# A change to a kernel

A Trainium2 kernel in raw Bass. Each change is traced through the code before it is run; then its result is given, and at the end why.

## The inputs

From the reference program:

~~~python
kernel_name = 'mk_seq_preln_d4_jaxref_r8_d91d40'
~~~

The reference program's inputs, by name, type and shape:

~~~text
L0_attn_x: float32 [4, 512, 128]
L0_attn_w_qkv: float32 [384, 128]
L0_attn_w_o: float32 [128, 128]
L0_ffn_q_node_w: float32 [15, 128]
L0_ffn_q_node_b: float32 [15]
L0_ffn_q_w1: float32 [16, 128, 64]
L0_ffn_q_b1: float32 [16, 64]
L0_ffn_q_w2: float32 [16, 64, 128]
L0_ffn_q_b2: float32 [16, 128]
L0_ffn_k_node_w: float32 [15, 128]
L0_ffn_k_node_b: float32 [15]
L0_ffn_k_w1: float32 [16, 128, 64]
L0_ffn_k_b1: float32 [16, 64]
L0_ffn_k_w2: float32 [16, 64, 128]
L0_ffn_k_b2: float32 [16, 128]
L0_ffn_v_node_w: float32 [15, 128]
L0_ffn_v_node_b: float32 [15]
L0_ffn_v_w1: float32 [16, 128, 64]
L0_ffn_v_b1: float32 [16, 64]
L0_ffn_v_w2: float32 [16, 64, 128]
L0_ffn_v_b2: float32 [16, 128]
L1_attn_Wq: float32 [128, 128]
L1_attn_Wk: float32 [128, 128]
L1_attn_Wv: float32 [128, 128]
L1_attn_Wout: float32 [128, 128]
L1_attn_bout: float32 [128]
L1_ffn_router_w: float32 [128, 16]
L1_ffn_router_b: float32 [16]
L1_ffn_w_gate: float32 [16, 128, 176]
L1_ffn_w_up: float32 [16, 128, 176]
L1_ffn_w_down: float32 [16, 176, 128]
L1_ffn_sw_gate: float32 [128, 176]
L1_ffn_sw_up: float32 [128, 176]
L1_ffn_sw_down: float32 [176, 128]
L2_attn_in_proj_w: float32 [256, 128]
L2_attn_conv_w: float32 [128, 1, 4]
L2_attn_conv_b: float32 [128]
L2_attn_x_proj_w: float32 [33, 128]
L2_attn_dt_proj_w: float32 [128, 1]
L2_attn_dt_proj_b: float32 [128]
L2_attn_A_log: float32 [128, 16]
L2_attn_out_proj_w: float32 [128, 128]
L2_ffn_Wg: float32 [128, 8]
L2_ffn_W1: float32 [8, 128, 256]
L2_ffn_W2: float32 [8, 128, 256]
L2_ffn_W3: float32 [8, 256, 128]
L3_attn_W_in: float32 [128, 128]
L3_attn_b_in: float32 [128]
L3_attn_W_gx: float32 [128, 128]
L3_attn_b_gx: float32 [128]
L3_attn_W_ga: float32 [128, 128]
L3_attn_b_ga: float32 [128]
L3_attn_a_param: float32 [128]
L3_attn_W_out: float32 [128, 128]
L3_attn_b_out: float32 [128]
L3_ffn_weight: float32 [8, 128, 128]
L3_ffn_bias: float32 [8, 128]
L3_ffn_router_weight: float32 [8, 128]
L3_ffn_router_bias: float32 [8]
~~~

## The kernel

This version passes the check below. Parts that the changes do not touch are left out, as marked.

~~~python
from contextlib import ExitStack
import numpy as np
import concourse.bass as bass
from concourse import mybir
F32 = mybir.dt.float32
BF16 = mybir.dt.bfloat16
U32 = mybir.dt.uint32
ALU = mybir.AluOpType
ACT = mybir.ActivationFunctionType
AX = mybir.AxisListType
P = 128
D = 128
NB, S = 4, 512
# ... lines 14 to 34 left out
NSTATE, DCONV = 16, 4
# ... lines 36 to 67 left out
    before = np.triu(np.ones((P, P), np.float32), 1)
# ... lines 69 to 74 left out
def build(nc, a, out):
    with ExitStack() as ctx:
# ... lines 77 to 80 left out
        def sem(name):
            if name not in held:
                held[name] = ctx.enter_context(nc.semaphore(name))
            return held[name]
# ... lines 85 to 88 left out
        sumrow, before, iota = sb("sumrow", [P, 4]), sb("before", [P, P], BF16), sb("iota", [P, 16])
# ... lines 90 to 122 left out
        a_neg = sb("a_neg", [P, NSTATE])
# ... lines 124 to 145 left out
        part_r, part_b = view(14336, S)[0:2 * NSTATE], view(14848, S // 2, BF16)[0:2 * NSTATE]
# ... lines 147 to 149 left out
        probsT0 = view(6656, TT * S).rearrange("p (k s) -> p k s", k=TT)
        gates = view(8704, S // 2, BF16)
        leaf = view(8960, S)
        token_sum, value_sum, attn0 = (sb(n, [P, NB]) for n in ("token_sum", "value_sum", "attn0"))
        expT = view(0, 4096).rearrange("p (r j s) -> p r j s", r=2, j=4)
        qparts = view(9856, 768, BF16).rearrange("p (i s) -> p i s", i=PARTS)
        kparts = view(10624, 768, BF16).rearrange("p (i s) -> p i s", i=PARTS)
        qrem, krem = view(11392, S), view(11904, S)
        vT1, vtok = view(6656, S), view(7168, S).rearrange("p (t h d) -> p t h d", t=TT, h=HEADS)
        headmax = view(7680, 2 * TT * 4).rearrange("p (r t j) -> p r t j", r=2, t=TT)
        maxrem = view(7712, 2 * TT * 4).rearrange("p (r t j) -> p r t j", r=2, t=TT)
        maxparts = view(7744, TT * PARTS * 4, BF16).rearrange("p (r t i j) -> p r t i j", r=2, t=TT, i=PARTS)
        sum_inv = view(7792, TT * 4).rearrange("p (t j) -> p t j", t=TT)
        max_rows = view(7808, S, BF16).rearrange("p (r s) -> p r s", r=2)
        head_raw, head_out = view(8320, S), view(8832, S)
        inv_rows = view(9344, S).rearrange("p (t j c) -> p t j c", t=TT, j=4)
        gact0 = view(0, 2 * S).rearrange("p (r s) -> p r s", r=2)
        prod0 = view(2048, 2 * S).rearrange("p (r s) -> p r s", r=2)
        hid0 = view(4096, 2 * S).rearrange("p (r s) -> p r s", r=2)
        def by_expert(at):
            return view(at, NT * E1).rearrange("p (t e) -> p t e", t=NT)
        def by_choice(n, dt=F32):
            return view(5632 + n * K1 * NT, K1 * NT, dt).rearrange("p (k t) -> p k t", k=K1)
        prob1, first1, second1, place_first, place_second = (by_expert(4096 + 256 * n) for n in range(5))
        top1 = view(5376, NT * 8).rearrange("p (t k) -> p t k", t=NT)
        top1_at = view(5504, NT * 8, U32).rearrange("p (t k) -> p t k", t=NT)
        expert_at, place, beyond, base, scatter_f, gather_f, pair_weight = (by_choice(n) for n in range(7))
        scatter_at, gather_at = by_choice(7, U32), by_choice(8, U32)
        peak1, sum1, sum1_inv = (view(5920 + NT * n, NT) for n in range(3))
        chosen1 = view(6016, NT * E1 // 2, BF16).rearrange("p (t e) -> p t e", t=NT)
        h_rows = view(6208, NT * D).rearrange("p (t d) -> p t d", t=NT)
        gathered = view(6208, 2 * NT * D).rearrange("p (t k d) -> p t k d", t=NT, k=K1)
        shared_act0, shared_act1, shared_hid0, shared_hid1 = (view(8256 + S * n, S) for n in range(4))
        x_in = view(10304, 2 * PT * D).rearrange("p (r t d) -> p r t d", r=2, t=PT)
        xT_in = view(11584, 2 * P).rearrange("p (r t) -> p r t", r=2)
        gate_act = view(11840, 2 * F1).rearrange("p (r f) -> p r f", r=2)
        hid_rows = view(12192, 4 * P).rearrange("p (r f) -> p r f", r=2)
        hidT = view(0, 4 * P).rearrange("p (r f t) -> p r f t", r=2, f=2)
        y_rows = view(512, 2 * PT * D).rearrange("p (r t d) -> p r t d", r=2, t=PT)
        zeros = view(10240, 2560)
        def batches(at):
            return view(at, NB * S).rearrange("p (b s) -> p b s", b=NB)
        def ring(at, n):
# ... lines 193 to 200 stand in the diff
        weight_parts = view(6208, NT * KSTACK // 2, BF16).rearrange("p (t n) -> p t n", t=NT)
        sel3 = batches(8192)
        RP = 4
        picked = ring(512, RP)
        q_bounce = nc.dram_tensor("q_bounce", [HEADS, PARTS, DH, S], BF16, kind="Internal").ap()
        k_bounce = nc.dram_tensor("k_bounce", [HEADS, PARTS, DH, S], BF16, kind="Internal").ap()
        expert_in = nc.dram_tensor("expert_in", [E1 * CAP, D], F32, kind="Internal").ap()
        expert_out = nc.dram_tensor("expert_out", [E1 * CAP, D], F32, kind="Internal").ap()
        x_ready, ln_done = sem("x_ready"), sem("ln_done")
        GTILES = 4 * TT
        STACKS, BOUNCES = 16 * PARTS * (1 + PARTS), 16 * 2 * PARTS
        stacked, max_stacked = ([sem(f"{n}{g}") for g in range(GROUPS)] for n in ("stacked", "max_stacked"))
        PAIR_LOADS = 16 * 5
        gathered_sem, x_loaded, y_stored = ([sem(f"{n}{g}") for g in range(m)] for n, m in
                                            (("gathered", NB), ("x_loaded", 2), ("y_stored", 2)))
        ATTN0, FFN0, ATTN1, FFN1, ATTN2, FFN2, ATTN3, FFN3 = range(8)
        def x_before(stage):
            return NB * (stage + 1)
        def outs_before(stage):
            return NB * (FFN0, FFN1, ATTN2, ATTN3).index(stage)
        setup = sem("setup")
        SETUP = ("eye_b", "hid1", "logits1", "chosen1", "places1", "dt_rep", "a_neg", "xpad", "parts2", "gap2", "apar", "apar_8",
                 "apar_16", "parts3")
        def run_tiles(engine, steps):
            per = 2 * PT
            def turn_of(u, begin):
                for c in range(per):
                    for k, step in enumerate(steps):
                        if step is None:
                            continue
                        if c >= k:
                            step(u, c - k, per * u + c - k, begin)
                        elif not begin:
                            step(u - 1, per + c - k, per * (u - 1) + per + c - k, False)
            turn_of(0, True)
            with engine.Fori(1, E1 // 4) as u:
                turn_of(u, False)
            last = E1 // 4 - 1
            for c in range(len(steps) - 1):
                for k, step in enumerate(steps):
                    if step is not None and k > c:
                        step(last, per + c - k, per * last + per + c - k, False)
        block = ctx.enter_context(nc.Block())
        @block.sync
        def _(sp):
# ... lines 246 to 290 left out
            load("attn2_loaded", a_neg[:], a["L2_attn_A_log"])
# ... lines 292 to 362 left out
            sp.wait_ge(sem("scattered"), 16 * K1 * NT)
            for q in range(2):
                load_tokens(q)
            for q in range(2, NPAIR + 2):
                if q < NPAIR:
                    sp.wait_ge(sem("xT1_ready"), PT * (q - 1))
                    load_tokens(q)
                    sp.wait_ge(sem("hid1_ready"), PT * (q - 1))
                    load_gate_up(q)
                sp.wait_ge(sem("y1_ready"), PT * (q - 1))
                if q < NPAIR:
                    load_down(q)
                sp.dma_start(pair_out[q - 2], y_rows[:, q % 2]).then_inc(y_stored[q % 2], 16)
            orr = out.rearrange("(t p) d -> p t d", p=P)
            for b in range(NB):
                sp.wait_ge(sem("out_rows"), b + 1)
                sp.dma_start(orr[:, b * TT:(b + 1) * TT, :], rows[:, b * TT:(b + 1) * TT, :]).then_inc(sem("stored"), 16)
            sp.wait_ge(sem("stored"), 16 * NB)
        @block.gpsimd
        def _(pool):
            clears = [(wraw, 0.0), (b2[:], 0.0), (node_b[:], 0.0), (eps[:], EPS), (one[:], 1.0), (woT[:], 0.0),
                      (zeros, 0.0), (shared_down[:], 0.0), (down_[:], 0.0), (v32[:], 0.0), (qstack[64:P, :, :], 0.0), (kstack[64:96, :, :], 0.0),
                      (kstack[96:P, :, :], 1.0), (wparts[:], 0.0), (ones_b[:], 1.0), (bias3[:], 0.0), (router1_row[:], 0.0),
                      (router3_row[:], 0.0)]
            assert len(clears) == N_CLEARED - 1
            for n, (t, value) in enumerate(clears):
                if n >= 1:
                    pool.wait_ge(sem("cleared"), n)
                pool.memset(t, value).then_inc(sem("cleared"), 1)
            pool.wait_ge(sem("cleared"), N_CLEARED - 1)
            pool.memset(v32[:, :, :, DH], 1.0).then_inc(sem("cleared"), 1)
            pool.wait_ge(setup, SETUP.index("places1") + 1)
            pool.wait_ge(sem("h_rows_ready"), NB)
            pool.wait_ge(sem("table_cleared"), 32)
            for t in range(NT):
                for k in range(K1):
                    nc.gpsimd.indirect_dma_start(
                        out=expert_in, out_offset=bass.IndirectOffsetOnAxis(ap=scatter_at[:, k, t:t + 1], axis=0),
                        in_=h_rows[:, t, :], in_offset=None, bounds_check=E1 * CAP - 1, oob_is_err=False).then_inc(sem("scattered"), 16)
            for r in range(2):
                pool.wait_ge(y_stored[r], 16 * (NPAIR // 2))
            for t in range(NT):
                for k in range(K1):
# ... lines 406 to 420 stand in the diff
                return psum[:, n, 0:m]
            def mm(out_, w, r, start=True, stop=True, **kw):
                return nc.tensor.matmul(out_, w, r, start=start, stop=stop, **kw)
            def norm_steps(s):
                n = NB * s
                def subtract_mean(b):
                    pe.wait_ge(x_ready, n + b + 1)
                    if b >= 2:
                        pe.wait_ge(sem("ln_squared"), n + b - 1)
                    mm(bank(b % 2), center[:], x[:, b, :]).then_inc(sem("ln_centered"), 1)
                def variance(b):
                    pe.wait_ge(sem("ln_squared"), n + b + 1)
                    if b >= 2:
                        pe.wait_ge(sem("ln_std"), n + b - 1)
                    for t in range(TT):
                        m = mm(psum[:, 2 + b % 2, t:t + 1], squares[:, b % 2, t * P:(t + 1) * P], mean[:, 0:1],
                               skip_group_check=True)
                    m.then_inc(sem("ln_var"), 1)
                def spread_rstd(b):
                    pe.wait_ge(sem("ln_diag"), n + b + 1)
                    if b >= 2:
                        pe.wait_ge(ln_done, n + b - 1)
                    mm(bank(4 + b % 2), ones[:], diag[:, b % 2, :]).then_inc(sem("ln_spread"), 1)
                return subtract_mean, variance, spread_rstd
            def center_one(s, b, at):
                n = NB * s
                pe.wait_ge(x_ready, n + b + 1)
                if b >= 1:
                    pe.wait_ge(ln_done, n + b)
                mm(bank(at), center[:], x[:, b, :]).then_inc(sem("ln_centered"), 1)
            def variance_one(s, b, at):
                pe.wait_ge(sem("ln_squared"), NB * s + b + 1)
                for t in range(TT):
                    m = mm(psum[:, at, t:t + 1], squares_one[:, t * P:(t + 1) * P], mean[:, 0:1], skip_group_check=True)
                m.then_inc(sem("ln_var"), 1)
            def spread_one(s, b, at):
                pe.wait_ge(sem("ln_diag"), NB * s + b + 1)
                mm(bank(at), ones[:], diag_one).then_inc(sem("ln_spread"), 1)
            def layer_norm(s, beside={}):
                subtract_mean, variance, spread_rstd = norm_steps(s)
                if s == 0:
                    pe.wait_ge(sem("ln_consts"), 48)
                    pe.wait_ge(x_ready, NB)
# ... lines 464 to 509 left out
            def out_of(b, i):
                f, c = divmod(i, HCH)
# ... lines 512 to 529 left out
            def hidden_chunk(b, i):
                f, c = divmod(i, HCH)
# ... lines 532 to 597 left out
            def score_for_max(b, g, i, first, ring=2):
                j, t = divmod(i, TT)
# ... lines 600 to 602 left out
                if i >= ring or not first:
                    pe.wait_ge(sem("maxed"), n * GTILES + i - ring + 1)
                mm(bank(i % ring), qstack[0:96, 4 * g + j, t * P:(t + 1) * P], kstack[0:96, 4 * g + j, :]).then_inc(sem("scores1"), 1)
# ... lines 606 to 612 left out
            def score(b, g, i, first):
                kt, j = divmod(i, 4)
# ... lines 615 to 653 left out
            def attend_batch(b, first, last):
                for g in range(GROUPS):
# ... lines 656 to 658 left out
                    for kt in range(TT):
                        for j in range(4):
# ... lines 661 to 666 left out
                            elif j == 1 and not begin:
# ... lines 668 to 765 left out
            def tile(c):
                p, j = divmod(c, PT)
# ... lines 768 to 811 left out
                    m = nc.tensor.transpose(psum[:, 6 + b % 2, t * P:(t + 1) * P], gathered[:, b * TT + t, 0, :], eye[:])
                m.then_inc(sem("batch_out"), 1)
            def project_in(b):
                pe.wait_ge(ln_done, NB * ATTN2 + b + 1)
                mm(bank(b % 2), wT[:, WX2, :], h[:, b, :])
                mm(bank(2 + b % 2), wT[:, WZ2, :], h[:, b, :]).then_inc(sem("proj2_done"), 1)
            def convolve(b):
                pe.wait_ge(sem("xin_ready"), b + 1)
                if b >= 2:
                    pe.wait_ge(sem("xconv_ready"), b - 1)
                for k in range(DCONV):
                    m = mm(bank(4 + b % 2), conv_diag[:, k, :], xpad[:, b, k:k + S], k == 0, k == DCONV - 1)
                m.then_inc(sem("conv_ready"), 1)
            def state_inputs(b):
                pe.wait_ge(sem("xconv_ready"), b + 1)
                mm(bank(2 + b % 2), wT[:, WSSM, :], xconv[:, b, :])
                mm(bank(4 + b % 2), dt_rep[:], xconv[:, b, :]).then_inc(sem("ssm_done"), 1)
            turn_back(0)
            for b in range(NB + 1):
                if b < NB:
                    subtract_mean(b)
                if b >= 1:
                    project_in(b - 1)
                    convolve(b - 1)
                if b + 1 < NB:
                    turn_back(b + 1)
                if b < NB:
                    if b >= 2:
                        pe.wait_ge(sem("bc_parts"), b - 1)
                    variance(b)
                if b >= 1:
                    state_inputs(b - 1)
                if b < NB:
                    spread_rstd(b)
            pe.wait_ge(sem("bc_parts"), NB)
            def add_state(b, n):
                pe.wait_ge(sem("read_ready"), b * NSTATE + n + 1)
                mm(bank(6), eye[:], read[:, n % 2, :], n == 0, n == NSTATE - 1).then_inc(sem("y_added"), 1)
            def project_out(b):
                pe.wait_ge(sem("ygate_ready"), b + 1)
                mm(bank(7), wT[:, WOUT2, :], ygate[:]).then_inc(sem("batch_out"), 1)
            def spread_b(b, n):
                mm(bank(n % 2), pick[:, n, :], wparts[:, b, :]).then_inc(sem("b_done"), 1)
# ... lines 855 to 861 stand in the diff
                    mm(bank(2 + n % RC), pick[:, NSTATE + n, :], wparts[:, b, :]).then_inc(sem("c_done"), 1)
                    if n == RC and not begin:
                        project_out(b - 1)
                    if n >= RC:
                        add_state(b, n - RC)
                    elif not begin:
                        add_state(b - 1, NSTATE + n - RC)
            spread_b(0, 0)
            spread_b(0, 1)
            for b in range(NB):
                states(b, b == 0, b == NB - 1)
            for n in range(NSTATE - RC, NSTATE):
                add_state(NB - 1, n)
            project_out(NB - 1)
            stage_norm(FFN2)
            pe.wait_ge(sem("ffn2_loaded"), 64)
            score_tokens(wg2[:], E2, 6)
            NC = 2 * E2
            def up2(b, i):
                e, k = divmod(i, 2)
                s0 = 2 * (i % 2)
                mm(bank(s0), w1_2[:, e, k * P:(k + 1) * P], h[:, b, :])
                mm(bank(s0 + 1), w2_2[:, e, k * P:(k + 1) * P], h[:, b, :]).then_inc(sem("up2_done"), 1)
            for i in range(2):
                up2(0, i)
            turn_weights(1, 4)
            def down2(b, i):
                e, k = divmod(i, 2)
                pe.wait_ge(sem("hid2_ready"), b * NC + i + 1)
                m = mm(bank(7), w3_2[:, e, k, :], hid0[:, i % 2, :], i == 0, i == NC - 1)
                m.then_inc(sem("down2_done"), 1)
            def experts2(b, begin):
                for i in range(NC):
                    e, k = divmod(i, 2)
                    if i >= 2 or not begin:
                        pe.wait_ge(sem("gact2_ready"), b * NC + i - 1)
                        pe.wait_ge(sem("prod2_ready"), b * NC + i - 1)
                        up2(b, i)
                    if k == 0:
                        if e >= 2 or not begin:
                            pe.wait_ge(sem("hid2_ready"), b * NC + 2 * (e - 1))
                        mm(bank(4 + e % 2), pick[:, e, :], wparts[:, b, :]).then_inc(sem("weights_spread"), 1)
                    if i == 1 and not begin:
# ... lines 905 to 907 left out
                    elif not begin:
# ... lines 909 to 933 left out
            def experts3(b, begin):
                for e in range(E3):
# ... lines 936 to 944 left out
                    elif not begin:
# ... lines 946 to 957 left out
        def _(act):
            def bank(n, m=S):
                return psum[:, n, 0:m]
            def f(out_, in_, func, **kw):
                return nc.scalar.activation(out_, in_, func, **kw)
            def center_and_square(n, b):
# ... lines 964 to 966 left out
                f(centered[:, b, :], bank(b % 2), ACT.Copy)
# ... lines 968 to 971 left out
            def center_and_square_one(s, b, at):
                act.wait_ge(sem("ln_centered"), NB * s + b + 1)
                f(centered_one, bank(at), ACT.Copy)
# ... lines 975 to 986 left out
            for k in range(3):
                act.wait_ge(sem("w_turned"), k + 1)
                f(wT[:, 4 * k:4 * k + 4, :], bank(4 + k).rearrange("p (n d) -> p n d", n=4), ACT.Copy).then_inc(sem("wT_ready"), 1)
            layer_norm(ATTN0)
            act.wait_ge(sem("attn0_mm"), 1)
            f(value_sum[:], psum[:, 0, 0:NB], ACT.Copy).then_inc(sem("attn0_out"), 1)
            act.wait_ge(sem("attn0_mm"), 2)
            f(attn0[:], psum[:, 1, 0:NB], ACT.Copy).then_inc(sem("attn0_out"), 1)
# ... lines 995 to 997 left out
            def trees(b, last):
# ... lines 999 to 1001 left out
                for i in range(0, n_hid, 2):
                    t, c = divmod(i, HCH)
# ... lines 1004 to 1009 left out
                    if i in (HCH + 2, 2 * HCH + 2):
                        act.wait_ge(sem("tree_out"), b * 3 + t)
                        f((qT0, kT0)[t - 1], bank(2 + t), ACT.Copy).then_inc(sem("qkv0_ready"), 1)
# ... lines 1013 to 1015 left out
                f(v0, bank(5), ACT.Copy).then_inc(sem("qkv0_ready"), 1)
                def copy_turned(t):
                    act.wait_ge(sem("probs_turned0"), b * TT + t + 1)
                    f(probsT0[:, :, t * P:(t + 1) * P], bank((2, 6)[t % 2]).rearrange("p (k q) -> p k q", k=TT),
                      ACT.Copy).then_inc(sem("probsT0"), 1)
                for t in range(TT):
# ... lines 1022 to 1024 left out
                    f(probs0[:, t % 2, :], bank(t % 2), ACT.Exp, bias=small[:, 1, t:t + 1], scale=SCALE0,
# ... lines 1026 to 1032 left out
            def copy_vT(b):
                act.wait_ge(sem("qkv1_done"), 3 * b + 3)
                f(vT1, bank(6), ACT.Copy).then_inc(sem("vT_ready"), 1)
            def copy_max_rows(b, g):
# ... lines 1037 to 1040 left out
                f(max_rows[0:4 * PARTS, g % 2, :], psum[0:4 * PARTS, 6, :], ACT.Copy).then_inc(sem("max_rows_ready"), 1)
            def copy_heads(b, g):
# ... lines 1043 to 1046 left out
                f(head_raw, bank(4), ACT.Copy).then_inc(sem("head_raw_ready"), 1)
            def exp_batch(b, first, last):
                for g in range(GROUPS):
                    n = GROUPS * b + g
                    begin = first and g == 0
                    for kt in range(TT):
                        for j in range(4):
# ... lines 1054 to 1057 left out
                            f(expT[:, kt % 2, j, :], bank(2 + i % 2), ACT.Exp).then_inc(sem("exp1"), 1)
# ... lines 1059 to 1075 left out
            f(prob1, prob1, ACT.Exp).then_inc(sem("act_setup"), 1)
            for b in range(NB):
                act.wait_ge(sem("h_turned"), b + 1)
                f(h_rows[:, b * TT:(b + 1) * TT, :], bank(1 + b % 2).rearrange("p (t d) -> p t d", t=TT),
                  ACT.Copy).then_inc(sem("h_rows_ready"), 1)
# ... lines 1081 to 1086 left out
            def copy_in(u, c, n, begin):
                act.wait_ge(sem("x1_turned"), n + 1)
                if c >= 2 or not begin:
                    act.wait_ge(sem("up1_done"), n - 1)
                f(xT_in[:, c % 2, :], psum[:, c % 2, 0:P], ACT.Copy).then_inc(sem("xT1_ready"), 1)
            def gate(u, c, n, begin):
                act.wait_ge(sem("up1_done"), n + 1)
                if c >= 2 or not begin:
                    act.wait_ge(sem("hid1_ready"), n - 1)
                f(gate_act[:, c % 2, :], psum[:, 2 + c % 2, 0:F1], ACT.Silu).then_inc(sem("gate1_ready"), 1)
            def copy_out(u, c, n, begin):
                r = c // PT
                act.wait_ge(sem("y1_done"), n + 1)
                if c % PT == 0 and not begin:
                    act.wait_ge(y_stored[r], 16 * u)
                f(y_rows[:, r, c % PT, :], psum[:, 6 + c % 2, 0:D], ACT.Copy).then_inc(sem("y1_ready"), 1)
            run_tiles(act, (copy_in, gate, None, copy_out))
            act.wait_ge(sem("attn2_loaded"), 80)
            f(a_neg[:], a_neg[:], ACT.Exp).then_inc(sem("act_setup"), 1)
            act.wait_ge(setup, SETUP.index("a_neg") + 1)
            def conv_silu(b):
                act.wait_ge(sem("conv_ready"), b + 1)
                f(xconv[:, b, :], bank(4 + b % 2), ACT.Silu, bias=conv_b[:]).then_inc(sem("xconv_ready"), 1)
            def softplus(b):
                n = 3 * b
                for i in range(2):
                    act.wait_ge(sem("dtv_ready"), b + i + 1)
                    f(dtl[:, b + i, :], dtv[:, b + i, :], ACT.Abs).then_inc(sem("dtl_step"), 1)
                for i in range(2):
                    act.wait_ge(sem("dtl_step"), n + i + 1)
                    f(dtl[:, b + i, :], dtl[:, b + i, :], ACT.Exp, scale=-1.0).then_inc(sem("dtl_step"), 1)
                for i in range(2):
                    act.wait_ge(sem("dtl_step"), n + 2 + i + 1)
                    f(dtl[:, b + i, :], dtl[:, b + i, :], ACT.Ln, bias=one[:]).then_inc(sem("dtl_step"), 1)
            for b in range(NB + 1):
                if b < NB:
                    center_and_square(NB * ATTN2, b)
                if b >= 1:
                    act.wait_ge(sem("proj2_done"), b)
                    f(xpad[:, b - 1, DCONV - 1:], bank((b - 1) % 2), ACT.Copy).then_inc(sem("xin_ready"), 1)
                    f(zgate[:, b - 1, :], bank(2 + (b - 1) % 2), ACT.Silu).then_inc(sem("zgate_ready"), 1)
                    conv_silu(b - 1)
                if b < NB:
                    deviation(NB * ATTN2, b)
                if b == NB - 1:
# ... lines 1132 to 1155 stand in the diff
                    if k == 2:
                        f(sel3[0:E3, b, :], psum[0:E3, at + b, :], ACT.Copy)
                    f(wparts[:, b, :], psum[0:KSTACK, at + b, :], ACT.Copy).then_inc(sem("route_parts"), 1)
            layer_norm(FFN2)
            act.wait_ge(setup, SETUP.index("gap2") + 1)
            f(sum1, peak1, ACT.Exp).then_inc(sem("act_setup"), 1)
            copy_parts(1, 4)
            NC = 2 * E2
            with act.Fori(0, NB) as b:
                for i in range(NC):
                    act.wait_ge(sem("up2_done"), b * NC + i + 1)
                    if i >= 2:
                        act.wait_ge(sem("prod2_ready"), b * NC + i - 1)
                    f(gact0[:, i % 2, :], bank(2 * (i % 2)), ACT.Silu).then_inc(sem("gact2_ready"), 1)
            layer_norm(ATTN3)
            act.wait_ge(sem("attn3_loaded"), 16 * 9)
            f(a_par[:, 1:2], a_par[:, 0:1], ACT.Abs).then_inc(sem("act_setup"), 1)
            act.wait_ge(sem("act_setup"), 4)
            f(a_par[:, 1:2], a_par[:, 1:2], ACT.Exp, scale=-1.0).then_inc(sem("act_setup"), 1)
            act.wait_ge(sem("act_setup"), 5)
            f(a_par[:, 1:2], a_par[:, 1:2], ACT.Ln, bias=one[:]).then_inc(sem("act_setup"), 1)
            act.wait_ge(setup, SETUP.index("apar_16") + 1)
            for b in range(NB):
                act.wait_ge(sem("proj3_done"), b + 1)
                f(xw[:, b, :], bank(b), ACT.Identity, bias=b_3[:, W_IN:W_IN + 1]).then_inc(sem("xw_ready"), 1)
            for b in range(NB):
                act.wait_ge(sem("proj3_done"), NB + b + 1)
                f(gx[:, b, :], bank(4 + b % 2), ACT.Sigmoid, bias=b_3[:, W_GX:W_GX + 1]).then_inc(sem("gx_ready"), 1)
                f(ga[:, b, :], bank(6 + b % 2), ACT.Sigmoid, bias=b_3[:, W_GA:W_GA + 1]).then_inc(sem("ga_ready"), 1)
            for b in range(NB):
                act.wait_ge(sem("ga_ready"), b + 1)
                f(dec[:, b, :], ga[:, b, :], ACT.Exp, scale=a_par[:, 2:3])
                f(drv[:, b, :], ga[:, b, :], ACT.Exp, scale=a_par[:, 3:4]).then_inc(sem("drv_step"), 1)
            for b in range(NB):
                act.wait_ge(sem("drv_step"), b + 1)
                f(drv[:, b, :], drv[:, b, :], ACT.Sqrt, scale=-1.0, bias=one[:]).then_inc(sem("drv_ready"), 1)
            layer_norm(FFN3)
            copy_parts(2, 1)
            for b in range(NB):
                act.wait_ge(sem("x_turned"), NB + b + 1)
                f(rows[:, b * TT:(b + 1) * TT, :], bank(b).rearrange("p (t d) -> p t d", t=TT), ACT.Copy).then_inc(sem("out_rows"), 1)
        @block.vector
        def _(dve):
            v = nc.vector
            def bank(n, m=S):
                return psum[:, n, 0:m]
# ... lines 1202 to 1215 left out
            def spread_factors(n, b):
# ... lines 1217 to 1221 left out
                for t in range(TT):
                    m = v.tensor_scalar(diag[:, b % 2, t * P:(t + 1) * P], eye[:], ln_rstd_t[:, b, t:t + 1], None, ALU.mult)
                m.then_inc(sem("ln_diag"), 1)
            def normalize(n, b):
                dve.wait_ge(sem("ln_spread"), n + b + 1)
                v.tensor_tensor(h[:, b, :], centered[:, b, :], bank(4 + b % 2), ALU.mult).then_inc(ln_done, 1)
# ... lines 1228 to 1236 left out
            def spread_factors_one(s, b):
# ... lines 1238 to 1241 left out
                for t in range(TT):
                    m = v.tensor_scalar(diag_one[:, t * P:(t + 1) * P], eye[:], ln_rstd_t[:, b, t:t + 1], None, ALU.mult)
                m.then_inc(sem("ln_diag"), 1)
            def normalize_one(s, b, at):
                dve.wait_ge(sem("ln_spread"), NB * s + b + 1)
                v.tensor_tensor(h[:, b, :], centered_one, bank(at), ALU.mult).then_inc(ln_done, 1)
# ... lines 1248 to 1262 left out
            def cut(b, tag, src, scale, parts, rem):
                st = Steps(tag + "_step", b, PARTS)
                st.did(v.tensor_scalar(parts(0), src, scale, None, ALU.mult))
                st.then(lambda: v.scalar_tensor_tensor(rem, src, scale, parts(0), ALU.mult, ALU.subtract))
# ... lines 1267 to 1291 left out
            def relu(b, i):
                t, c = divmod(i, HCH)
# ... lines 1294 to 1297 left out
            def trees(b, last):
# ... lines 1299 to 1309 left out
                for t in range(TT):
# ... lines 1311 to 1313 left out
                    v.tensor_scalar(small[:, 1, t:t + 1], small[:, 0, t:t + 1], -SCALE0, None, ALU.mult).then_inc(sem("shift0"), 1)
# ... lines 1315 to 1319 left out
                    v.tensor_scalar(probs0[:, t % 2, :], probs0[:, t % 2, :], small[:, 3, t:t + 1], None, ALU.mult).then_inc(sem("probs0"), 1)
# ... lines 1321 to 1340 left out
            def maximum(b, g, i, ring=2):
                j, t = divmod(i, TT)
                dve.wait_ge(sem("scores1"), (GROUPS * b + g) * GTILES + i + 1)
                v.reduce_max(headmax[:, g % 2, t, j:j + 1], bank(i % ring), AX.X).then_inc(sem("maxed"), 1)
# ... lines 1345 to 1356 left out
            def divide_heads(b, g):
# ... lines 1358 to 1361 left out
                v.tensor_tensor(head_out, head_raw, bank(5), ALU.mult).then_inc(sem("head_out_ready"), 1)
# ... lines 1363 to 1446 left out
            st.then(lambda: v.tensor_tensor(prob1, prob1, each(sum1_inv, E1), ALU.mult))
# ... lines 1448 to 1454 left out
            for k in range(K1):
                st.did(v.tensor_tensor(pair_weight[:, k, :], top1[:, :, k], sum1_inv, ALU.mult))
            st.did(v.tensor_scalar(base, expert_at, float(CAP), None, ALU.mult))
            def shared_products(b):
                for n, (src, gates_, dst, rr) in enumerate(((5, shared_act0, shared_hid0, slice(0, P)),
# ... lines 1460 to 1464 left out
                    m = v.tensor_tensor(dst[rr], psum[rr, src, :], gates_[rr], ALU.mult)
# ... lines 1466 to 1471 left out
            for oh, dst in ((first1, place_first), (second1, place_second)):
                st.did(v.tensor_tensor(dst, scores1, oh, ALU.mult))
# ... lines 1474 to 1478 left out
            st.did(v.scalar_tensor_tensor(pair_weight, place, float(CAP), pair_weight, ALU.is_lt, ALU.mult))
            st.did(v.tensor_tensor(scatter_f, place, base, ALU.add))
            st.then(lambda: v.scalar_tensor_tensor(scatter_f, beyond, SKIP, scatter_f, ALU.mult, ALU.add))
# ... lines 1482 to 1488 left out
            def hidden_rows(u, c, n, begin):
# ... lines 1490 to 1492 left out
                v.tensor_tensor(hid_rows[:, c % 2, 0:F1], psum[:, 2 + c % 2, F1:2 * F1], gate_act[:, c % 2, :],
                                ALU.mult).then_inc(sem("hid1_ready"), 1)
# ... lines 1495 to 1500 left out
            def combine(b):
                dve.wait_ge(gathered_sem[b], 16 * K1 * TT)
                for t in range(b * TT, (b + 1) * TT):
                    m = v.tensor_scalar(gathered[:, t, 0, :], gathered[:, t, 0, :], pair_weight[:, 0, t:t + 1], None, ALU.mult)
                m.then_inc(sem("max_step"), 1)
                dve.wait_ge(sem("max_step"), NB * GROUPS * PARTS + b + 1)
                for t in range(b * TT, (b + 1) * TT):
                    m = v.scalar_tensor_tensor(gathered[:, t, 0, :], gathered[:, t, 1, :], pair_weight[:, 1, t:t + 1],
                                               gathered[:, t, 0, :], ALU.mult, ALU.add)
                m.then_inc(sem("combined"), 1)
            def add_routed(b):
                dve.wait_ge(sem("batch_out"), b + outs_before(FFN1) + 1)
                add_to_x(b, 6 + b % 2)
            dve.wait_ge(sem("wT_ready"), 3)
            v.tensor_scalar(dt_rep[:], ones[:], wT[:, WSSM, 2 * NSTATE:2 * NSTATE + 1], None, ALU.mult).then_inc(setup, 1)
            dve.wait_ge(sem("act_setup"), 2)
            v.tensor_scalar(a_neg[:], a_neg[:], -1.0, None, ALU.mult).then_inc(setup, 1)
            for k in range(DCONV):
                v.tensor_scalar(conv_diag[:, k, :], eye[:], conv_w[:, k:k + 1], None, ALU.mult)
            v.memset(xpad[:, :, 0:DCONV - 1], 0.0).then_inc(setup, 1)
            def state_inputs(b):
                dve.wait_ge(sem("ssm_done"), b + 1)
                v.tensor_scalar(dtv[:, b, :], bank(4 + b % 2), dt_w[:], dt_b[:], ALU.mult, ALU.add).then_inc(sem("dtv_ready"), 1)
                bcp = psum[0:2 * NSTATE, 2 + b % 2, :]
                st = Steps("k_step", b, 4, NB * PARTS)
                st.did(v.tensor_copy(wparts[0:32, b, :], bcp))
                st.then(lambda: v.tensor_tensor(part_r, bcp, wparts[0:32, b, :], ALU.subtract))
                st.then(lambda: v.tensor_copy(part_b, part_r))
                st.then(lambda: v.tensor_copy(wparts[32:64, b, :], part_b))
                st.end()
                v.tensor_tensor(wparts[64:96, b, :], part_r, part_b, ALU.subtract).then_inc(sem("bc_parts"), 1)
            combine(0)
            add_routed(0)
            def steps_taken(b):
                for i in range(2):
                    dve.wait_ge(sem("dtl_step"), 3 * b + 4 + i + 1)
                    dve.wait_ge(sem("dtv_ready"), b + i + 1)
                    v.scalar_tensor_tensor(dt[:, b + i, :], dtv[:, b + i, :], 0.0, dtl[:, b + i, :], ALU.max,
                                           ALU.add).then_inc(sem("dt_ready"), 1)
                for i in range(2):
                    dve.wait_ge(sem("dt_ready"), b + i + 1)
                    v.tensor_tensor(dtx[:, b + i, :], dt[:, b + i, :], xconv[:, b + i, :], ALU.mult).then_inc(sem("dtx_ready"), 1)
            for b in range(NB + 2):
                if b >= 2:
                    state_inputs(b - 2)
                if b + 1 < NB:
                    combine(b + 1)
                if b < NB:
                    spread_factors(NB * ATTN2, b)
                if b + 1 < NB:
                    add_routed(b + 1)
                if b < NB:
                    normalize(NB * ATTN2, b)
# ... lines 1554 to 1566 stand in the diff
                dve.wait_ge(sem("c_done"), i + 1)
                if n >= 2 or not begin:
                    dve.wait_ge(sem("y_added"), i - 1)
                dve.wait_ge(sem("scanned"), i + 1)
                v.tensor_tensor(read[:, n % 2, :], bank(2 + n % RC), state[:, n % RB, :], ALU.mult).then_inc(sem("read_ready"), 1)
            def gate_batch(b, begin):
                dve.wait_ge(sem("y_added"), b * NSTATE + NSTATE)
                dve.wait_ge(sem("zgate_ready"), NB)
                v.tensor_tensor(ygate[:], bank(6), zgate[:, b, :], ALU.mult).then_inc(sem("ygate_ready"), 1)
            def add_batch(b):
                dve.wait_ge(sem("batch_out"), b + outs_before(ATTN2) + 1)
                add_to_x(b, 7)
            def states(b, begin):
                for n in range(NSTATE + 1):
# ... lines 1581 to 1591 stand in the diff
            add_batch(NB - 1)
            layer_norm(FFN2)
            NC = 2 * E2
            dve.wait_ge(ln_done, NB * FFN2 + NB)
            v.memset(weight_parts, 0.0).then_inc(setup, 1)
            dve.wait_ge(sem("route_scored"), 2)
            st = Steps("q_step", 0, R2_STEPS, Q_STEPS + R1_STEPS)
            two_best(st, psum[:, 6, 0:NT * E2].rearrange("p (t e) -> p t e", t=NT), E2)
            v.tensor_tensor(peak1, top1[:, :, 1], top1[:, :, 0], ALU.subtract).then_inc(setup, 1)
            dve.wait_ge(sem("act_setup"), 3)
            st.did(v.tensor_scalar(sum1_inv, sum1, 1.0, None, ALU.add))
            st.then(lambda: v.reciprocal(pair_weight[:, 0, :], sum1_inv))
            st.then(lambda: v.tensor_tensor(pair_weight[:, 1, :], sum1, pair_weight[:, 0, :], ALU.mult))
            st.wait()
            for k, one_hot in enumerate((first1, second1)):
                st.did(v.tensor_tensor(one_hot[:, :, 0:E2], one_hot[:, :, 0:E2], each(pair_weight[:, k, :], E2), ALU.mult))
            st.then(lambda: v.tensor_tensor(weight2, first1[:, :, 0:E2], second1[:, :, 0:E2], ALU.add))
            dve.wait_ge(setup, SETUP.index("parts2") + 1)
            st.then(lambda: v.tensor_copy(weight_parts[:, :, 0:E2], weight2))
            st.then(lambda: v.tensor_tensor(weight_rem, weight2, weight_parts[:, :, 0:E2], ALU.subtract))
            st.then(lambda: v.tensor_copy(weight_parts[:, :, 32:32 + E2], weight_rem))
            st.wait()
            st.end()
            v.tensor_tensor(weight_parts[:, :, 64:64 + E2], weight_rem, weight_parts[:, :, 32:32 + E2],
                            ALU.subtract).then_inc(sem("route_weights"), 1)
            with dve.Fori(0, NB) as b:
                for i in range(NC):
                    e, k = divmod(i, 2)
                    s0, r = 2 * (i % 2), i % 2
                    dve.wait_ge(sem("gact2_ready"), b * NC + i + 1)
                    v.tensor_tensor(prod0[:, r, :], bank(s0 + 1), gact0[:, r, :], ALU.mult).then_inc(sem("prod2_ready"), 1)
                    dve.wait_ge(sem("weights_spread"), b * E2 + e + 1)
                    if i >= 2:
                        dve.wait_ge(sem("down2_done"), b * NC + i - 1)
                    dve.wait_ge(sem("prod2_ready"), b * NC + i + 1)
                    v.tensor_tensor(hid0[:, r, :], bank(4 + e % 2), prod0[:, r, :], ALU.mult).then_inc(sem("hid2_ready"), 1)
                dve.wait_ge(sem("down2_done"), b * NC + NC)
                add_to_x(b, 7)
            layer_norm(ATTN3)
            dve.wait_ge(sem("act_setup"), 6)
            v.scalar_tensor_tensor(a_par[:, 1:2], a_par[:, 0:1], 0.0, a_par[:, 1:2], ALU.max, ALU.add).then_inc(setup, 1)
            dve.wait_ge(setup, SETUP.index("apar") + 1)
            v.tensor_scalar(a_par[:, 2:3], a_par[:, 1:2], -8.0, None, ALU.mult).then_inc(setup, 1)
            v.tensor_scalar(a_par[:, 3:4], a_par[:, 1:2], -16.0, None, ALU.mult).then_inc(setup, 1)
            for b in range(NB):
                dve.wait_ge(sem("gx_ready"), b + 1)
                v.tensor_tensor(gx[:, b, :], gx[:, b, :], xw[:, b, :], ALU.mult).then_inc(sem("max_step"), 1)
            for b in range(NB):
                dve.wait_ge(sem("max_step"), MAX_STEPS + NB)
                dve.wait_ge(sem("drv_ready"), b + 1)
                v.tensor_tensor(gx[:, b, :], gx[:, b, :], drv[:, b, :], ALU.mult).then_inc(sem("max_step"), 1)
                dve.wait_ge(sem("max_step"), MAX_STEPS + NB + b + 1)
                v.tensor_tensor_scan(st3[:, b, :], dec[:, b, :], gx[:, b, :], 0.0, ALU.mult, ALU.add).then_inc(sem("state3_ready"), 1)
# ... lines 1645 to 1659 left out
            def pick_experts(b, begin):
                for e in range(E3):
# ... lines 1662 to 1664 left out
                    v.tensor_tensor(picked[:, e % RP, :], h[:, b, :], bank(3 + e % RP), ALU.mult).then_inc(sem("picked_ready"), 1)
# ... lines 1666 to 1684 left out
~~~

## The check

Each version is built for the chip and then run in the instruction-level simulator with its race detector on. The run must end, and the outputs must be finite and agree with the reference within bounds. A version can fail by a data race, a semaphore race, a deadlock, NaN or inf, wrong values, a read of memory that it has not written, or a refusal by the build. The simulator fills memory that was never written with NaN and refuses most reads of bytes that still belong to an earlier tile. The race detector takes semaphore waits and drains, with what follows from them, as order. Queue order serves between TensorE's matmuls and transposes, except in the row-tile case below; on another engine it does not order a compute instruction's write after an earlier compute instruction's read, whatever the distance. It also counts as data races, when nothing orders them, two engines on one PSUM bank and 32-partition quadrant, reads included; two matmuls from different row tiles of one tiling mode into one bank and quadrant; and two Pool instructions in which different Q7 cores both read or both write the same 16 partitions, the cores being counted from each operand's start partition. A wait on an engine's compute instruction covers its earlier compute instructions. Most reads of SBUF or PSUM bytes last written under another tensor's name are refused, padding included.

## Change 1, to the kernel above

~~~diff
--- before.py
+++ after.py
@@ -193,8 +193,8 @@
             return view(at, n * S).rearrange("p (r s) -> p r s", r=n)
         dt, dtx, zgate = (batches(NB * S * n) for n in range(3))
         xconv, dtl, dtv = batches(6144), batches(10240), batches(12288)
-        RB, RC, RD = 4, 2, 2
-        drive, bcast_b, state = (ring(6144 + RB * S * n, RB) for n in range(3))
+        RB, RC = 4, 4
+        drive, decay, state = (ring(6144 + RB * S * n, RB) for n in range(3))
         read = ring(6144 + 3 * RB * S, 2)
         xw, gx, ga, dec, drv, st3 = (batches(NB * S * n) for n in range(6))
         weight2, weight_rem = (view(at, NT * E2).rearrange("p (t e) -> p t e", t=NT) for at in (5120, 5248))
@@ -406,15 +406,6 @@
                     nc.gpsimd.indirect_dma_start(
                         out=gathered[:, t, k, :], out_offset=None, in_=expert_out,
                         in_offset=bass.IndirectOffsetOnAxis(ap=gather_at[:, k, t:t + 1], axis=0)).then_inc(gathered_sem[t // TT], 16)
-            def drive_states(b, begin):
-                for n in range(NSTATE):
-                    pool.wait_ge(sem("b_spread"), b * NSTATE + n + 1)
-                    if n >= RB or not begin:
-                        pool.wait_ge(sem("scanned"), b * NSTATE + n - RB + 1)
-                    nc.gpsimd.tensor_tensor(drive[:, n % RB, :], dtx[:, b, :], bcast_b[:, n % RB, :], ALU.mult).then_inc(sem("drive_ready"), 1)
-            pool.wait_ge(sem("dtx_ready"), NB)
-            for b in range(NB):
-                drive_states(b, b == 0)
         @block.tensor
         def _(pe):
             def bank(n, m=S):
@@ -855,7 +846,7 @@
             def states(b, begin, last):
                 for n in range(NSTATE):
                     if n + 2 < NSTATE or not last:
-                        pe.wait_ge(sem("b_spread"), b * NSTATE + n + 1)
+                        pe.wait_ge(sem("drive_ready"), b * NSTATE + n + 1)
                         spread_b(*((b, n + 2) if n + 2 < NSTATE else (b + 1, n + 2 - NSTATE)))
                     if n >= RC or not begin:
                         pe.wait_ge(sem("read_ready"), b * NSTATE + n - RC + 1)
@@ -1132,24 +1123,13 @@
                     softplus(0)
             softplus(NB - 2)
             act.wait_ge(sem("dtx_ready"), NB)
-            def take_b(b, n, begin):
-                act.wait_ge(sem("b_done"), b * NSTATE + n + 1)
-                if n >= RB or not begin:
-                    act.wait_ge(sem("drive_ready"), b * NSTATE + n - RB + 1)
-                f(bcast_b[:, n % RB, :], bank(n % 2), ACT.Copy).then_inc(sem("b_spread"), 1)
-            def states(b, begin, last):
+            def decays(b, begin):
                 for n in range(NSTATE):
-                    if n + 2 < NSTATE:
-                        take_b(b, n + 2, begin)
-                    elif not last:
-                        take_b(b + 1, n + 2 - NSTATE, False)
-                    if n >= RD or not begin:
-                        act.wait_ge(sem("scanned"), b * NSTATE + n - RD + 1)
-                    f(bank(4 + n % RD), dt[:, b, :], ACT.Exp, scale=a_neg[:, n:n + 1]).then_inc(sem("decay_ready"), 1)
-            take_b(0, 0, True)
-            take_b(0, 1, True)
-            for b in range(NB):
-                states(b, b == 0, b == NB - 1)
+                    if n >= RB or not begin:
+                        act.wait_ge(sem("scanned"), b * NSTATE + n - RB + 1)
+                    f(decay[:, n % RB, :], dt[:, b, :], ACT.Exp, scale=a_neg[:, n:n + 1]).then_inc(sem("decay_ready"), 1)
+            for b in range(NB):
+                decays(b, b == 0)
             def copy_parts(k, at):
                 for b in range(NB):
                     act.wait_ge(sem("route_weights_turned"), NB * (k - 1) + b + 1)
@@ -1554,13 +1534,17 @@
                 if b == NB:
                     steps_taken(0)
             steps_taken(NB - 2)
+            def drive_in(b, n):
+                i = b * NSTATE + n
+                dve.wait_ge(sem("b_done"), i + 1)
+                v.tensor_tensor(drive[:, n % RB, :], bank(n % 2), dtx[:, b, :], ALU.mult).then_inc(sem("drive_ready"), 1)
             def scan(b, n, begin):
                 i = b * NSTATE + n
                 dve.wait_ge(sem("decay_ready"), i + 1)
                 dve.wait_ge(sem("drive_ready"), i + 1)
                 if n >= RB or not begin:
                     dve.wait_ge(sem("read_ready"), i - RB + 1)
-                v.tensor_tensor_scan(state[:, n % RB, :], bank(4 + n % RD), drive[:, n % RB, :], 0.0,
+                v.tensor_tensor_scan(state[:, n % RB, :], decay[:, n % RB, :], drive[:, n % RB, :], 0.0,
                                      ALU.mult, ALU.add).then_inc(sem("scanned"), 1)
             def read_state(b, n, begin):
                 i = b * NSTATE + n
@@ -1581,11 +1565,16 @@
                     if n == 2 and not begin:
                         gate_batch(b - 1, False)
                     if n < NSTATE:
+                        if n + 1 < NSTATE:
+                            drive_in(b, n + 1)
+                        elif b + 1 < NB:
+                            drive_in(b + 1, 0)
                         scan(b, n, begin)
                     if n >= 1:
                         read_state(b, n - 1, begin)
                     if n == 2 * RC and not begin:
                         add_batch(b - 1)
+            drive_in(0, 0)
             for b in range(NB):
                 states(b, b == 0)
             gate_batch(NB - 1, False)
~~~

### Trace

1. Hunks in diff order.
 - Rings: `RD` is dropped, `RC` goes from 2 to 4, and `bcast_b` becomes `decay` at the same place. With S = 512, drive is 6144..8192, decay 8192..10240, state 10240..12288, read 12288..13312.
 - Pool: `drive_states` and its waits on `b_spread`, `scanned` and `dtx_ready` go.
 - TensorE `states`: the wait before `spread_b` moves from `b_spread` to `drive_ready`. Through `RC`, the C banks become 2..5 and `add_state` lags by four.
 - ScalarE: `take_b` goes, and `decays` writes the exponential into SBUF instead of banks 4 and 5.
 - VectorE: new `drive_in` reads bank n%2 and dtx, writes drive and increments `drive_ready`; `scan` reads `decay`. The loop calls `drive_in` one index ahead of `scan`, with `drive_in(0, 0)` first.

2. Does the first `drive_in` race with xconv, which shares 6144..8192 and which VectorE read in `steps_taken`? `drive_in(0,0)` waits `b_done >= 1`, and TensorE reaches that after `pe.wait_ge(sem("bc_parts"), NB)`. The fourth `bc_parts` comes from `state_inputs(3)` at loop b = 5, after `steps_taken(0)` at b = 4, so the reads of xconv 0 and 1 and the writes of dtx 0 and 1 are covered. Slots 0 and 1 are therefore ordered. Slot 2 is written after `b_done >= 3`; `spread_b(0,2)` waits `drive_ready >= 1`, from `drive_in(0,0)`, which is issued after `steps_taken(2)`. Slots 2 and 3 are thus ordered as well. TensorE's own reads of xconv precede its `b_done`.

3. Is a drive slot rewritten while `scan` still reads it? `drive_in(i)` overwrites what `scan(i-4)` read. VectorE already passed `dve.wait_ge(sem("scanned"), ...)` in `read_state(i-4)`, issued two loop trips earlier. That wait closes it without relying on queue order.

4. B banks: `spread_b(i)` refills bank i%2 after `drive_ready >= i-1`, so `drive_in(i-2)` has finished reading. One PSUM input and one SBUF input on VectorE is legal, as the Trainium skill's PSUM page allows one tensor input from PSUM.

5. Decay ring: ScalarE writes index i after `scanned >= i-3`, so `scan(i-4)` is done. Its first write over the old `gathered` bytes follows `act.wait_ge(sem("dtx_ready"), NB)`, which covers VectorE's earlier combine work, and, through its `batch_out` waits, TensorE's transposes of `gathered`. The state and read rings lie over dtl and dtv; `scan(0)` waits `decay_ready >= 1`, which follows that same ScalarE wait. No race there.

6. C banks 4 and 5 are new to the C matmuls. Earlier readers are `normalize` and the dtv product on VectorE, covered by `bc_parts >= 4`, and `conv_silu` on ScalarE, covered by `xconv_ready`. A refill of index i waits `read_ready >= i-3`, which is right for a ring of four.

7. Can the longer lag of `add_state` stall against the two-slot `read` ring? `read_state(j)` waits `y_added >= j-1`, so it needs `add_state(j-2)`. With `RC` = 4 that is issued in TensorE trip j+2, behind `pe.wait_ge(sem("drive_ready"), b * NSTATE + n + 1)`, meaning `drive_ready >= j+3`, hence `drive_in(j+2)`.
 - Early trip, j = 2: VectorE trip 3 issues `drive_in(4)`, `scan(3)`, `read_state(2)`. TensorE trip 4 waits `drive_ready >= 5`, which `drive_in(4)` supplies; `add_state(0)` follows and `y_added` reaches 1. It proceeds.
 - Middle, j = 8: trip 9 issues `drive_in(10)` first, giving 11, and TensorE trip 10 needs 11. It proceeds with no slack.
 - j = 14: trip 15 issues `drive_in(1,0)`, index 16, giving `drive_ready` = 17. TensorE trip 16 (batch 1, n = 0) needs 17, issues `add_state(0,12)`, and `y_added` reaches 13, which `read_state(14)` wants.

8. The end of batch 0, j = 15. VectorE's loop is `range(NSTATE + 1)`, and at n = 16 the guard `if n < NSTATE:` skips both `drive_in` and `scan`. Only `read_state(0, 15)` is issued, with i = 15: since n >= 2, it waits `y_added >= 14`. The count is 13.
 - The fourteenth increment is `add_state(0,13)`, from `add_state(b - 1, NSTATE + n - RC)` with n = 1 of batch 1.
 - Before it TensorE trip n = 1 waits `drive_ready >= 16 + 1 + 1 = 18`, since n + 2 < NSTATE.
 - VectorE has issued `drive_in` for indices 0..16, which makes 17. Index 17 is `drive_in(1,1)`, issued in `states(1)` at n = 0, after the blocked `read_state(0,15)`.

 VectorE waits on TensorE's `y_added`, TensorE on VectorE's `drive_ready`. No other engine increments either one now that the Pool producer is gone. This is a closed cycle independent of timing.

9. Could TensorE still get `add_state(0,13)` out another way? Its queue is in program order for waits, and the tail loop over `range(NSTATE - RC, NSTATE)` runs only for batch NB-1. The earlier kernel had `RC` = 2, which put `add_state(13)` in trip 15 of the same batch, and a B wait fed by ScalarE.

10. A second stall of the same kind stands behind it. `gate_batch(0)` at VectorE n = 2 waits `y_added >= 16`; `add_state(0,15)` sits in TensorE trip n = 3, behind `drive_ready >= 20`, while VectorE has only issued up to 19.

11. Weighing: the ring and bank accesses in steps 2 to 6 are ordered by semaphores, so no race is expected before the stall. The cycle of step 8 occurs on every schedule at the end of batch 0. The forecast is a hang between TensorE and VectorE.

Verdict before the run: it deadlocks (chance of passing: 2 in 100).

### Result

The version deadlocked.

~~~text
DeadlockException: Deadlock detected!
simulate(): machine quiescent with 52 timeline(s) still parked — deadlock:
  core 0 I-3561: parked on SemWait { wait: SyncWait { sync_type: semaphore, id: 206, ant_name: Some("drive_ready"), wait_mode: sem_ge_imm, wait_value: Some(18), wait_reg: None }, receive_overhead_ns: 29 }
  core 0 I-471: parked on SemWait { wait: SyncWait { sync_type: semaphore, id: 141, ant_name: Some("out_rows"), wait_mode: sem_ge_imm, wait_value: Some(1), wait_reg: None }, receive_overhead_ns: 0 }
  core 0 I-5792: parked on SemWait { wait: SyncWait { sync_type: semaphore, id: 235, ant_name: Some("scanned"), wait_mode: sem_ge_imm, wait_value: Some(17), wait_reg: None }, receive_overhead_ns: 8 }
~~~

## Trying a fix

Step 8 found it: TensorE's `drive_ready` wait for 18 is batch 1, n = 1; ScalarE's `scanned` wait for 17 and Sync's `out_rows` follow. The sums need their old lag of two, apart from the four C banks; this also clears step 10, unlike moving one `drive_in`.

~~~diff
--- before.py
+++ after.py
@@ -194,5 +194,5 @@
         dt, dtx, zgate = (batches(NB * S * n) for n in range(3))
         xconv, dtl, dtv = batches(6144), batches(10240), batches(12288)
-        RB, RC = 4, 4
+        RB, RC, YLAG = 4, 4, 2
         drive, decay, state = (ring(6144 + RB * S * n, RB) for n in range(3))
         read = ring(6144 + 3 * RB * S, 2)
@@ -852,15 +852,15 @@
                         pe.wait_ge(sem("read_ready"), b * NSTATE + n - RC + 1)
                     mm(bank(2 + n % RC), pick[:, NSTATE + n, :], wparts[:, b, :]).then_inc(sem("c_done"), 1)
-                    if n == RC and not begin:
+                    if n == YLAG and not begin:
                         project_out(b - 1)
-                    if n >= RC:
-                        add_state(b, n - RC)
+                    if n >= YLAG:
+                        add_state(b, n - YLAG)
                     elif not begin:
-                        add_state(b - 1, NSTATE + n - RC)
+                        add_state(b - 1, NSTATE + n - YLAG)
             spread_b(0, 0)
             spread_b(0, 1)
             for b in range(NB):
                 states(b, b == 0, b == NB - 1)
-            for n in range(NSTATE - RC, NSTATE):
+            for n in range(NSTATE - YLAG, NSTATE):
                 add_state(NB - 1, n)
             project_out(NB - 1)
~~~

`add_state(0,13)` returns to trip 15, which needs `drive_ready` 16, and `add_state(0,15)` to batch 1, n = 1, which needs 18, issued before `gate_batch(0)`. `project_out` moves along, so its `ygate_ready` wait still precedes the overwrite of bank 6. The tail adds indices 14 and 15 once each. The remaining risk is a race at the first ring writes or in left-out norm lines that the stall hid; steps 2 to 6 speak against it. Chance of passing: 88 in 100.

The patched version passed the check.

It was not run on a chip. The patch cures the order: with `YLAG`, the sum that `read_state(0, 15)` needs comes in trip 15. It gives up the four-trip lag of `add_state`. The four C banks stay, but in trip i `add_state` already waited for `read_ready` >= i - 1, so TensorE runs at most three indices ahead. Another place to mend is VectorE's loop, whose trip n = 16 skips `drive_in`. Moving only `drive_in(1, 1)` there would clear step 8's stall but leave step 10's, which needs `drive_ready` at 20 before `gate_batch(0)`.

## Why change 1 failed

The deciding rule comes from the code: each engine meets its waits in queue order, so a wait that an instruction queued behind it must satisfy, directly or through another engine, never ends.

The kernel before the change had the same extra VectorE trip. There TensorE waited on `b_spread`, incremented by ScalarE, which waits for Pool's `drive_ready` in turn, and `RC` = 2 kept the sums two trips behind.

A chip would hang too (not run): the Trainium skill's page on debugging hangs lists unsatisfiable semaphore waits as a cause.

The trace in hindsight. The forecast of a hang was right, and steps 8 and 9 decided it: the printed parked wait is the one that step 8 names.

Step 7's zero slack recounts: for j = 14, `drive_in(1, 0)` brings `drive_ready` to 17, just what TensorE trip 16 needs.

Step 10's second cycle is real in the code but was not reached. The patched version does not have it: `add_state(0, 15)` sits in batch 1, n = 1, behind `drive_ready` >= 18, while VectorE reaches `gate_batch(0)` with the count at 19.

The failing run stopped before it could test the later trips of steps 2 to 6. The patched version ran all of them without a race.

To carry over. When a producer moves onto the queue of an engine that also consumes, or the lag between two engines grows, recount in the steady trips and at every batch boundary which index the producer has reached when the consumer blocks; a drain trip that skips the producer can close a cycle.
